# A change to a kernel

A Trainium2 kernel in raw Bass. Each change is traced through the code before it is run; then its result is given, and at the end why.

## The inputs

The reference program's inputs, by name, type and shape:

~~~text
x: float32 [4096, 128]
adj: int32 [4096, 4096]
L0_gnn_W: float32 [128, 128]
L0_gnn_a: float32 [256, 1]
L0_ffn_ln1_w: float32 [128]
L0_ffn_ln2_w: float32 [128]
L0_ffn_wq: float32 [128, 128]
L0_ffn_wk: float32 [64, 128]
L0_ffn_wv: float32 [64, 128]
L0_ffn_wo: float32 [128, 128]
L0_ffn_router_w: float32 [8, 128]
L0_ffn_w1: float32 [8, 341, 128]
L0_ffn_w2: float32 [8, 128, 341]
L0_ffn_w3: float32 [8, 341, 128]
L1_gnn_W_w: float32 [128, 128]
L1_gnn_W_b: float32 [128]
L1_gnn_a: float32 [256, 1]
L1_ffn_router_w1: float32 [128, 64]
L1_ffn_router_b1: float32 [64]
L1_ffn_router_w2: float32 [64, 6]
L1_ffn_router_b2: float32 [6]
L1_ffn_expert_w1: float32 [6, 128, 128]
L1_ffn_expert_b1: float32 [6, 128]
L1_ffn_expert_w2: float32 [6, 128, 128]
L1_ffn_expert_b2: float32 [6, 128]
L1_ffn_expert_w3: float32 [6, 128, 128]
L1_ffn_expert_b3: float32 [6, 128]
L2_gnn_W: float32 [128, 128]
L2_gnn_b: float32 [128]
L2_gnn_a: float32 [128, 1]
L2_ffn_Wg: float32 [128, 8]
L2_ffn_bg: float32 [8]
L2_ffn_bias: float32 [8]
L2_ffn_W1: float32 [8, 128, 256]
L2_ffn_b1: float32 [8, 256]
L2_ffn_W2: float32 [8, 256, 128]
L2_ffn_b2: float32 [8, 128]
L3_gnn_W: float32 [128, 128]
L3_gnn_b_W: float32 [128]
L3_gnn_a_vec: float32 [256]
L3_gnn_b_a: float32 [1]
L3_ffn_Wg: float32 [128, 8]
L3_ffn_bg: float32 [8]
L3_ffn_W1: float32 [8, 128, 256]
L3_ffn_b1: float32 [8, 256]
L3_ffn_W2: float32 [8, 256, 128]
L3_ffn_b2: float32 [8, 128]
~~~

## The kernel

This version passes the check below. Parts that the changes do not touch are left out, as marked.

~~~python
from contextlib import ExitStack, contextmanager
import numpy as np
import concourse.bass as bass
from concourse import mybir
ALU = mybir.AluOpType
ACT = mybir.ActivationFunctionType
AX = mybir.AxisListType
F32 = mybir.dt.float32
BF16 = mybir.dt.bfloat16
U8 = mybir.dt.uint8
I32 = mybir.dt.int32
RMAX = bass.bass_isa.ReduceOp.max
P = 128
N = 4096
D = 128
T = N // P
G = 4
NG = T // G
GW = G * P
IC = 1024
NI = N // IC
NB = IC // P
# ... lines 23 to 29 stand in the diff
        self.tensor, self.width, self.used = tensor, width, 0
    def cut(self, shape, dt=F32, align=1):
        size = {F32: 4, I32: 4, BF16: 2, U8: 1}[dt]
        n = int(np.prod(shape[1:]))
        columns = -(-n * size // 4)
        start = -(-self.used // align) * align
        assert start + columns <= self.width, (shape, start, self.width)
        self.used = start + columns
        flat = self.tensor[0:shape[0], start:start + columns]
        if dt != F32:
            flat = flat.bitcast(dt)[:, 0:n]
# ... lines 41 to 46 left out
    marks, before = (k.work.used, k.banks.used), k.nc.snapshot_sems()
# ... lines 48 to 56 left out
def is_later(count):
    return not isinstance(count, int) or count > 0
def wait_apart(engine, sem, value, passed):
    engine.wait_ge(sem, value).then_inc(passed, 1)
def layer_norm_stats(k, name):
    nc, x = k.nc, k.x
    with stage(k), ExitStack() as ctx:
        sb = lambda shape, dt=F32: k.work.cut(shape, dt)
        sem = lambda n: nc.alloc_semaphore(f"{name}_{n}")
# ... lines 66 to 72 left out
        def _(dve):
            with dve.Fori(0, T // 4) as i:
                for u in range(4):
                    at = bass.ds(i * 4 + u, 1)
# ... lines 77 to 83 left out
            nc.vector.scalar_tensor_tensor(out=diff[:], in0=diff[:], scalar=0.25, in1=diff[:],
                                           op0=ALU.mult, op1=ALU.mult).then_inc(step_done, 1)
            dve.wait_ge(step_done, 2)
            nc.vector.scalar_tensor_tensor(out=var[:], in0=m2[:], scalar=1.0 / D, in1=diff[:],
                                           op0=ALU.mult, op1=ALU.add).then_inc(step_done, 1)
# ... lines 89 to 91 left out
            nc.vector.reciprocal(k.rstd[:], std[:]).then_inc(step_done, 1)
            dve.wait_ge(step_done, 4)
            nc.vector.scalar_tensor_tensor(out=k.shift[:], in0=mean2[:], scalar=-0.5, in1=k.rstd[:],
                                           op0=ALU.mult, op1=ALU.mult)
# ... lines 96 to 103 left out
        sb = lambda shape, dt=F32: k.work.cut(shape, dt)
# ... lines 105 to 113 left out
def gnn_project(k, name, kind, t):
# ... lines 115 to 118 left out
    with stage(k), ExitStack() as ctx:
        sb = lambda shape, dt=F32: k.work.cut(shape, dt)
        sem = lambda n: nc.alloc_semaphore(f"{name}_{n}")
        ps = lambda shape: k.banks.cut(shape, align=512)
# ... lines 123 to 136 left out
        xT_ps = [ps([P, GW]) for u in range(2)]
        v_ps = [ps([P, G, D]) for u in range(2)]
        a_ps = [ps([P, GW]) for u in range(2)]
        s_ps = ps([P, 512])
        b_ps, wa_ps, c_ps, sum_ps = s_ps[:, 0:T], s_ps[:, 64:66], s_ps[:, 68:70], s_ps[:, 128:128 + D]
# ... lines 142 to 174 left out
        def _(pe):
            def transposes(g, u):
                pe.wait_ge(xn_ready, g + 1)
                if is_later(g - 1):
                    pe.wait_ge(xT_ready, g - 1)
                for j in range(G):
                    last = nc.tensor.transpose(xT_ps[u][:, j * P:(j + 1) * P], xn[u][:, j, :], k.ident[:])
                last.then_inc(tr_done, 1)
            def project(g, u):
                pe.wait_ge(xT_ready, g + 1)
                if is_later(g - 1):
# ... lines 186 to 188 left out
                for j in range(G):
                    block_T = xT[u][:, j * P:(j + 1) * P]
                    last = nc.tensor.matmul(v_ps[u][:, j, :], block_T, W[:], start=True, stop=True)
                    if not tanh:
                        nc.tensor.matmul(b_ps[:, bass.ds(g * G + j, 1)], block_T, wa[:, 1:2], start=True, stop=True)
# ... lines 194 to 210 left out
            with pe.Fori(1, NG // 2 - 1) as i:
# ... lines 212 to 221 left out
        def _(act):
            def copy_T(g, u):
                act.wait_ge(tr_done, g + 1)
                if is_later(g - 1):
                    act.wait_ge(v_done, g - 1)
                nc.scalar.activation(xT[u][:], xT_ps[u][:], ACT.Copy).then_inc(xT_ready, 1)
            def take(g, u):
# ... lines 229 to 231 left out
                else:
                    act.wait_ge(v_done, g + 1)
                    nc.scalar.activation(a_row[:, bass.ds(g * GW, GW)], a_ps[u][:], ACT.Identity,
# ... lines 235 to 243 left out
            with act.Fori(1, NG // 2 - 1) as i:
# ... lines 245 to 253 left out
        def _(dve):
            links = [0]
            def link(ins):
                links[0] += 1
                ins.then_inc(chain, 1)
                dve.wait_ge(chain, links[0])
            def normalise(g, u):
                if is_later(g - 1):
                    dve.wait_ge(tr_done, g - 1)
                for j in range(G):
                    at = bass.ds(g * G + j, 1)
                    last = nc.vector.tensor_scalar(xn[u][:, j:j + 1, :], x[:, at, :], k.rstd[:, at], k.shift[:, at],
                                                   ALU.mult, ALU.add)
                last.then_inc(xn_ready, 1)
            def take(g, u):
                dve.wait_ge(v_done, g + 1)
                at = bass.ds(g * G, G)
                if tanh:
                    if is_later(g - 1):
                        dve.wait_ge(h_taken, g - 1)
                    nc.vector.tensor_tensor(h[u][:], v_ps[u][:], b_row[:, None, :].to_broadcast([P, G, D]),
                                            ALU.add).then_inc(h_ready, 1)
                    nc.vector.tensor_copy(V[:, at, 0:D], v_ps[u][:]).then_inc(v_taken, 1)
                elif bias is not None:
                    nc.vector.tensor_tensor(V[:, at, 0:D], v_ps[u][:], b_row[:, None, :].to_broadcast([P, G, D]),
# ... lines 279 to 281 left out
            def reduce_h(g, u):
                at = bass.ds(g * G, G)
# ... lines 284 to 286 left out
                nc.vector.tensor_tensor(h[u][:], h[u][:], aw_row[:, None, :].to_broadcast([P, G, D]),
                                        ALU.mult).then_inc(h_scaled, 1)
# ... lines 289 to 291 left out
            if not tanh:
                if bias is not None:
                    nc.vector.tensor_copy(b_wide[:], bc[:, 0:1].to_broadcast([P, P])).then_inc(wide_ready, 1)
                dve.wait_ge(wa_done, 1 if bias is None else 2)
                link(nc.vector.tensor_copy(wa[:], wa_ps))
                nc.vector.tensor_copy(wa_wide[:], wa[:, 0:1].to_broadcast([P, P])).then_inc(wa_ready, 1)
                if bias is not None:
                    if has_ba:
                        link(nc.vector.tensor_copy(const2[:], c_ps))
# ... lines 301 to 314 left out
            with dve.Fori(1, NG // 2 - 1) as i:
# ... lines 316 to 328 left out
            else:
                dve.wait_ge(v_taken, NG)
                link(nc.vector.tensor_scalar(b_col[:], b_ps, const2[:, 1:2], None, ALU.add))
# ... lines 332 to 335 left out
            if not tanh:
                dve.wait_ge(a_taken, NG)
                link(nc.vector.tensor_scalar(a_row[:], a_row[:], b_all[:], 0.8, ALU.add, ALU.mult))
# ... lines 339 to 341 left out
            else:
                dve.wait_ge(exp_ready, 1)
                link(nc.vector.tensor_scalar(h_sum[:], h_sum[:], 0.0, None, ALU.not_equal))
                link(nc.vector.tensor_tensor(b_exp[:], b_exp[:], h_sum[:], ALU.mult))
                dve.wait_ge(ones_set, 1)
                dve.wait_ge(v_taken, NG)
                with dve.Fori(0, T // 4) as i:
                    for u in range(4):
                        at = bass.ds(i * 4 + u, 1)
                        nc.vector.tensor_scalar(V[:, at, :], V[:, at, :], b_exp[:, at], None, ALU.mult)
def gnn_attend(k, name, kind, t, load_adj):
# ... lines 353 to 356 left out
    with stage(k), ExitStack() as ctx:
        sb = lambda shape, dt=F32: k.work.cut(shape, dt)
        sem = lambda n: nc.alloc_semaphore(f"{name}_m_{n}")
# ... lines 360 to 362 left out
        den, lone, inv, lone_inv = (sb([P, NB]) for _ in range(4))
        low = sb([P, NB, D]) if elu else None
        adj = [sb([P, IC], I32) for u in range(RING)] if load_adj else None
        acc = k.banks.cut([P, NB, 256], align=512)
        e_ready, p_ready, p_used, acc_taken = (sem(n) for n in ("e_ready", "p_ready", "p_used", "acc_taken"))
# ... lines 368 to 371 left out
        if load_adj:
            @block.sync
            def _(sp):
                def load(s, jt, ic, u):
                    if is_later(s - (RING - 1)):
                        sp.wait_ge(mask_ready, s - (RING - 1))
                    sp.dma_start(adj[u][:], k.dram["adjT"][bass.ds(jt * P, P), bass.ds(ic * IC, IC)]).then_inc(adj_in[u], 16)
                for u in range(2):
                    load(u, u, 0, u)
                with sp.Fori(1, T // 2) as i:
                    for u in range(2):
                        load(i * 2 + u, i * 2 + u, 0, u)
                with sp.Fori(1, NI) as ic:
                    with sp.Fori(0, T // 2) as i:
# ... lines 386 to 388 left out
        def _(act):
            def exps(ic, i, u):
                s = ic * T + i * 2 + u
                if is_later(s - 1):
                    wait_apart(act, p_ready, s - 1, act_passed)
                nc.scalar.activation(e[u][:], a_row[:, bass.ds(ic * IC, IC)], ACT.Exp,
                                     bias=b_col[:, bass.ds(i * 2 + u, 1)]).then_inc(e_ready, 1)
            def take(ic):
                act.wait_ge(p_used, ic * T + T)
                if is_later(ic):
                    act.wait_ge(x_added, ic)
                nc.scalar.activation(num[:], acc[:, :, 0:VW], ACT.Copy).then_inc(acc_taken, 1)
# ... lines 401 to 404 left out
            if tanh:
                take(0)
                with act.Fori(1, NI) as ic:
                    take(ic)
            else:
                for u in range(2):
                    exps(0, 0, u)
                with act.Fori(1, T // 2) as i:
                    for u in range(2):
                        exps(0, i, u)
                with act.Fori(1, NI) as ic:
# ... lines 416 to 419 left out
                    with act.Fori(1, T // 2) as i:
# ... lines 421 to 425 left out
        def _(dve):
            def weights(ic, i, u):
                s = ic * T + i * 2 + u
                at, cols = bass.ds(i * 2 + u, 1), bass.ds(ic * IC, IC)
# ... lines 430 to 433 left out
                if is_later(s - 1):
                    dve.wait_ge(p_used, s - 1)
                if tanh:
                    nc.vector.tensor_copy(p[u][:, None, :], mask[:, at, cols]).then_inc(p_ready, 1)
                else:
                    dve.wait_ge(e_ready, s + 1)
                    nc.vector.scalar_tensor_tensor(out=p[u][:, None, :], in0=e[u][:, None, :], scalar=b_exp[:, at],
                                                   in1=mask[:, at, cols], op0=ALU.max, op1=ALU.mult).then_inc(p_ready, 1)
            def finish(ic, links):
                dve.wait_ge(acc_taken, ic + 1)
                tiles = bass.ds(ic * NB, NB)
                def link(n, ins):
                    ins.then_inc(chain, 1)
                    dve.wait_ge(chain, links + n)
# ... lines 448 to 484 left out
        def _(pe):
            def step(ic, i, u, first=False, last=False):
# ... lines 487 to 491 left out
                ins.then_inc(p_used, 1)
# ... lines 493 to 517 left out
        sb = lambda shape, dt=F32: k.work.cut(shape, dt)
# ... lines 519 to 523 left out
def ffn_transpose(k, name, spec, t, src=None):
# ... lines 525 to 527 left out
    with stage(k), ExitStack() as ctx:
        sb = lambda shape, dt=F32: k.work.cut(shape, dt)
        sem = lambda n: nc.alloc_semaphore(f"{name}_t_{n}")
        ps = lambda shape: k.banks.cut(shape, align=512)
# ... lines 532 to 558 left out
        def _(dve):
# ... lines 560 to 567 left out
            def keep(g, u):
                dve.wait_ge(xs_ready, g + 1)
                nc.vector.tensor_copy(t["xT"][:, bass.ds(g * GW, GW)], xs[u][:]).then_inc(xT_ready, 1)
# ... lines 571 to 590 left out
        def _(act):
            def copy_T(g, u):
# ... lines 593 to 596 left out
                nc.scalar.activation(xs[u][:], xT_ps[u][:], ACT.Copy, scale=ln2[:] if gated else 1.0).then_inc(xs_ready, 1)
# ... lines 598 to 660 left out
def ffn_route(k, name, spec, t):
    nc, E, router = k.nc, spec["E"], spec["router"]
    logits, gates = t["logits"], t["gates"]
    with stage(k), ExitStack() as ctx:
        sb = lambda shape, dt=F32: k.work.cut(shape, dt)
        sem = lambda n: nc.alloc_semaphore(f"{name}_r_{n}")
# ... lines 667 to 685 left out
        def _(dve):
            links = [0]
            def link(ins):
                links[0] += 1
                ins.then_inc(chain, 1)
                dve.wait_ge(chain, links[0])
# ... lines 692 to 717 left out
            if router == "softmax_norm":
# ... lines 719 to 722 left out
                tt(one[:], top[0][:], one[:], ALU.mult)
            elif router != "mask":
                nc.vector.tensor_tensor(two[:], top[1][:], top[0][:], ALU.subtract).then_inc(to_exp, 1)
                dve.wait_ge(exp_done, 2 if softmax else 1)
                link(nc.vector.tensor_scalar(one[:], two[:], 1.0, None, ALU.add))
                link(nc.vector.reciprocal(one[:], one[:]))
                tt(two[:], two[:], one[:], ALU.mult)
            if router != "mask":
                tt(sel[0][:], sel[0][:], wide(one), ALU.mult)
                tt(sel[1][:], sel[1][:], wide(two), ALU.mult)
                tt(gates[:], sel[0][:], sel[1][:], ALU.add)
def ffn_experts(k, name, spec, t):
# ... lines 735 to 743 left out
    with stage(k), ExitStack() as ctx:
        sb = lambda shape, dt=F32: k.work.cut(shape, dt)
        sem = lambda n: nc.alloc_semaphore(f"{name}_e_{n}")
        ps = lambda shape: k.banks.cut(shape, align=512)
# ... lines 748 to 756 left out
        in_ps = [ps([P, GW]) for u in range(HS)]
        up_ps = [ps([P, GW]) for u in range(HS)] if gated else None
        mid_ps = [ps([P, GW]) for u in range(2)] if deep else None
        y_ps = [ps([P, G, D]) for u in range(2)]
# ... lines 761 to 777 left out
        def _(pe):
            def first_product(c, n):
                e, m = units[n]
                lo, w = sum(hidden[:m]), hidden[m]
# ... lines 782 to 787 left out
                cols = xT[:, bass.ds(c * GW, GW)]
                ins = nc.tensor.matmul(in_ps[u][0:w, :], w_in[:, e, lo:lo + w], cols, start=True, stop=True)
                if gated:
                    ins = nc.tensor.matmul(up_ps[u][0:w, :], w_up[:, e, lo:lo + w], cols, start=True, stop=True)
# ... lines 792 to 797 left out
            def out_product(c, n):
# ... lines 799 to 803 left out
                for b in range(G):
                    ins = nc.tensor.matmul(y_ps[e % 2][:, b, :], hid[u][0:w, b * P:(b + 1) * P], w_out[0:w, e, m, :],
                                           start=m == 0 and b == 0, stop=m == M - 1, skip_group_check=True)
# ... lines 807 to 822 left out
            with pe.Fori(0, NG - 1) as c:
# ... lines 824 to 828 left out
        def _(act):
# ... lines 830 to 853 left out
            if deep:
                unit(0, 0)
                with act.Fori(0, NG - 1) as c:
# ... lines 857 to 863 left out
            else:
                with act.Fori(0, NG) as c:
# ... lines 866 to 868 left out
        def _(dve):
            def product(c, n):
# ... lines 871 to 874 left out
                nc.vector.tensor_tensor(hid[u][0:w, :], act_out[n % 2][0:w, :], up_ps[u][0:w, :], ALU.mult).then_inc(hid_ready, 1)
            n_chain = 2 if bias else 1
            def add(c, e):
                done = (c * E + e) * n_chain
                dve.wait_ge(out_done, (c * E + e) * M + M + HS)
                for b in range(G):
                    at = bass.ds(c * G + b, 1)
                    ins = nc.vector.scalar_tensor_tensor(out=x[:, at, :], in0=y_ps[e % 2][:, b:b + 1, :], scalar=gates[:, at, e:e + 1],
                                                         in1=x[:, at, :], op0=ALU.mult, op1=ALU.add)
                ins.then_inc(y_taken, 1)
                dve.wait_ge(y_taken, c * E + e + 3)
                if bias:
                    for b in range(G):
                        at = bass.ds(c * G + b, 1)
                        ins = nc.vector.scalar_tensor_tensor(out=x[:, at, :], in0=b_out[:, e:e + 1, :], scalar=gates[:, at, e:e + 1],
                                                             in1=x[:, at, :], op0=ALU.mult, op1=ALU.add)
# ... lines 891 to 898 left out
            with dve.Fori(0, NG) as c:
# ... lines 900 to 913 left out
        sb = lambda shape, dt=F32: k.work.cut(shape, dt)
# ... lines 915 to 924 left out
def rms_norm_scale(k, r, dram_r):
    nc = k.nc
    with stage(k), ExitStack() as ctx:
        sem = lambda n: nc.alloc_semaphore(f"rms_{n}")
# ... lines 929 to 947 left out
        def _(dve):
# ... lines 949 to 953 left out
            nc.vector.tensor_scalar(k.rstd[:], k.rstd[:], 1.0 / D, 1e-6, ALU.mult, ALU.add).then_inc(sum_ready, 1)
            dve.wait_ge(root_ready, 1)
            nc.vector.reciprocal(k.rstd[:], k.rstd[:])
NH, NKV, HD = 4, 2, 32
HV = HD + 1
PARTS = 3
def causal_attention(k, dram_r):
    with stage(k):
        kept = {"ka": k.work.cut([P, NKV, N], BF16), "kb": k.work.cut([2 * HD + 1, NKV, N], BF16),
                "v": k.work.cut([P, T, NKV, HV])}
        q_parts = k.nc.dram_tensor("q_parts", (PARTS, P, N), BF16, kind="Internal").ap()
        k_parts = k.nc.dram_tensor("k_parts", (PARTS, NKV * HD, N), BF16, kind="Internal").ap()
        attention_project(k, kept, q_parts, k_parts)
        attention_attend(k, kept, q_parts, dram_r)
def attention_project(k, kept, q_parts, k_parts):
    nc, x, d, ka, kb, v = k.nc, k.x, k.dram, kept["ka"], kept["kb"], kept["v"]
    scale = 1.0 / float(np.sqrt(np.float32(HD)))
    with stage(k), ExitStack() as ctx:
        sb = lambda shape, dt=F32: k.work.cut(shape, dt)
        sem = lambda n: nc.alloc_semaphore(f"ap_{n}")
        ps = lambda shape: k.banks.cut(shape, align=512)
        KW = NKV * HD
# ... lines 976 to 985 left out
        xT_ps = [ps([P, GW]) for u in range(2)]
        f_ps = [ps([P, 2, GW]), ps([P, 2, GW])]
        v_ps = [ps([P, GW]) for u in range(2)]
# ... lines 989 to 1006 left out
        def _(sp):
# ... lines 1008 to 1011 left out
            for c in range(NG):
# ... lines 1013 to 1019 left out
                if c % 2:
                    cols = slice((c - 1) * GW, (c + 1) * GW)
                    sp.wait_ge(parts_out[1], 16 * c + 16)
                    for row, part in enumerate((0, 1, 2, 0)):
                        sp.dma_start(ka[row * HD:(row + 1) * HD, :, cols],
                                     k_parts[part][:, cols].rearrange("(h r) t -> r h t", r=HD)).then_inc(parts_in, 16)
                    for row, part in enumerate((0, 1)):
                        sp.dma_start(kb[row * HD:(row + 1) * HD, :, cols],
                                     k_parts[part][:, cols].rearrange("(h r) t -> r h t", r=HD)).then_inc(parts_in, 16)
# ... lines 1029 to 1031 left out
        def _(pool):
            nc.gpsimd.memset(v[:, :, :, HD:HV], 1.0)
        @block.tensor
        def _(pe):
            pe.wait_ge(weights_in, 16 * len(loads))
            for c in range(NG + 1):
                if c < NG:
# ... lines 1039 to 1041 left out
                    for j in range(G):
                        ins = nc.tensor.transpose(xT_ps[c % 2][:, j * P:(j + 1) * P], xn[:, j, :], k.ident[:])
                    ins.then_inc(tr_done, 1)
                if c:
                    last, xT = c - 1, xs[(c - 1) % 2]
                    pe.wait_ge(xs_ready, c)
                    for n, (w, width) in enumerate((((w_q, w_qr), P), ((w_k, w_kr), KW))):
                        if last:
                            pe.wait_ge(rotated, 4 * last - 4 + 2 * n + 1)
                        nc.tensor.matmul(f_ps[n][0:width, 0, :], w[0][:], xT[:], start=True, stop=True)
                        nc.tensor.matmul(f_ps[n][0:width, 1, :], w[1][:], xT[:], start=True, stop=True).then_inc(f_done, 1)
# ... lines 1053 to 1059 left out
        def _(act):
# ... lines 1061 to 1063 left out
            for c in range(NG + 1):
                if c < NG:
# ... lines 1066 to 1068 left out
                    nc.scalar.activation(xs[c % 2][:], xT_ps[c % 2][:], ACT.Copy, scale=ln1[:]).then_inc(xs_ready, 1)
                if c:
                    last = c - 1
                    for n in range(2):
# ... lines 1073 to 1075 left out
                        nc.scalar.activation(parts[n][:, 0, :], full[n][:], ACT.Copy).then_inc(high_ready, 1)
                    for n in range(2):
                        act.wait_ge(rest_ready, 2 * last + n + 1)
                        nc.scalar.activation(parts[n][:, 1, :], rest[n][:], ACT.Copy).then_inc(mid_ready, 1)
        @block.vector
        def _(dve):
            links = [0]
            def link(ins):
                links[0] += 1
                ins.then_inc(chain, 1)
                dve.wait_ge(chain, links[0])
            nc.vector.memset(kb[2 * HD:2 * HD + 1, :, :], 1.0)
            link(nc.vector.tensor_tensor(rms[:], k.rstd[:], k.rstd[:], ALU.mult))
            link(nc.vector.tensor_tensor(rms[:], rms[:], k.var[:], ALU.mult))
            nc.vector.tensor_scalar(rms[:], rms[:], 1e-6, None, ALU.add).then_inc(scaled, 1)
            dve.wait_ge(rms_ready, 1)
            link(nc.vector.reciprocal(rms[:], rms[:]))
            nc.vector.tensor_tensor(h_scale[:], k.rstd[:], rms[:], ALU.mult)
            link(nc.vector.tensor_tensor(h_shift[:], k.shift[:], rms[:], ALU.mult))
            for c in range(NG + 1):
                if c < NG:
                    if c:
                        dve.wait_ge(tr_done, c)
                    for j in range(G):
                        at = c * G + j
                        ins = nc.vector.tensor_scalar(xn[:, j, :], x[:, at, :], h_scale[:, at:at + 1], h_shift[:, at:at + 1],
                                                      ALU.mult, ALU.add)
                    ins.then_inc(xn_ready, 1)
                if c:
# ... lines 1105 to 1108 left out
                    for n, (w, mul) in enumerate(((P, scale), (KW, 1.0))):
                        dve.wait_ge(f_done, 2 * last + n + 1)
                        nc.vector.scalar_tensor_tensor(out=full[n][:], in0=f_ps[n][0:w, 0, :], scalar=mul,
                                                       in1=cos[last % 2][0:w, :], op0=ALU.mult, op1=ALU.mult)
                        nc.vector.scalar_tensor_tensor(out=rest[n][:], in0=f_ps[n][0:w, 1, :], scalar=mul,
                                                       in1=sin[last % 2][0:w, :], op0=ALU.mult, op1=ALU.mult).then_inc(rotated, 1)
# ... lines 1115 to 1120 left out
                    dve.wait_ge(v_done, last + 1)
                    nc.vector.tensor_copy(v[:, last * G:(last + 1) * G, :, 0:HD],
                                          v_ps[last % 2][:, 0:G * KW].rearrange("p (t h e) -> p t h e", t=G, e=HD)).then_inc(v_taken, 1)
                    for n in range(2):
                        dve.wait_ge(rest_ready, 2 * last + n + 1)
                        dve.wait_ge(mid_ready, 2 * last + n + 1)
                        nc.vector.tensor_tensor(parts[n][:, 2, :], rest[n][:], parts[n][:, 1, :], ALU.subtract).then_inc(parts_ready, 1)
def attention_attend(k, kept, q_parts, dram_r):
    nc, x, d, ka, kb, v = k.nc, k.x, k.dram, kept["ka"], kept["kb"], kept["v"]
    with stage(k), ExitStack() as ctx:
        sb = lambda shape, dt=F32: k.work.cut(shape, dt)
# ... lines 1132 to 1155 stand in the diff
        loads = [(w_o[:], d["at_w_o"]), (tri[:], d["at_tri"]), (triT[:], d["at_triT"])]
        def scans_before(c):
            return SCANS * c * (c + 1) // 2
        def units_before(c):
            return UNITS * c * (c + 1) // 2
        @block.sync
        def _(sp):
            def load_q(c):
                cols, u = slice(c * GW, (c + 1) * GW), c % 2
                for row, part in enumerate((0, 0, 0, 1)):
                    sp.dma_start(qa[u][row * HD:(row + 1) * HD, :, :],
                                 q_parts[part][:, cols].rearrange("(h r) t -> r h t", r=HD)).then_inc(q_in[u], 16)
                for row, part in enumerate((2, 1)):
                    sp.dma_start(qb[u][row * HD:(row + 1) * HD, :, :],
                                 q_parts[part][:, cols].rearrange("(h r) t -> r h t", r=HD)).then_inc(q_in[u], 16)
            def store_top(c):
                sp.wait_ge(top_copied, c + 1)
                sp.dma_start(qb[c % 2][2 * HD:2 * HD + 1, :, :], top_row[:]).then_inc(top_in, 16)
            load_q(0)
            for out, src in loads:
                sp.dma_start(out, src).then_inc(weights_in, 16)
            load_q(1)
            store_top(0)
            for c in range(NG):
                if c + 2 < NG:
                    sp.wait_ge(s_done, units_before(c + 1))
                    load_q(c + 2)
                if c + 1 < NG:
                    store_top(c + 1)
                sp.wait_ge(r_ready, c + 1)
                sp.dma_start(dram_r[c * GW:(c + 1) * GW, :].rearrange("(t p) d -> p t d", p=P), r[:]).then_inc(r_out, 16)
# ... lines 1187 to 1193 stand in the diff
                b, head = n // NH, n % NH
                at, width = scans_before(c) + sc * SCANS + n, (b + 1) * P if diagonal else GW
                if is_later(at - 1):
                    pe.wait_ge(scan_taken, at - 1)
                out = scan_ps[n % 2]
# ... lines 1199 to 1205 stand in the diff
                at, lo = units_before(c) + sc * UNITS + n, j * P if diagonal else 0
                if is_later(at - 1):
                    pe.wait_ge(p_ready, at - 1)
                for h in range(2):
                    keys, head, out = bass.ds(sc * GW + j * P, P), kv * 2 + h, s_ps[kv][:, h, lo:GW]
# ... lines 1211 to 1226 stand in the diff
                    scores(c, sc, n, diagonal)
                    if c + 1 < NG:
                        scan(c + 1, sc, 2 * n)
                        scan(c + 1, sc, 2 * n + 1)
                    if n:
                        values(c, sc, n - 1, diagonal)
                values(c, sc, UNITS - 1, diagonal)
            pe.wait_ge(q_in[0], 16 * 6)
            pe.wait_ge(constants_ready, 4)
            for n in range(SCANS):
                scan(0, 0, n, diagonal=True)
            pe.wait_ge(top_ready, 1)
# ... lines 1239 to 1247 stand in the diff
                    pe.wait_ge(o_taken, c)
                if c + 1 < NG:
                    pe.wait_ge(q_in[(c + 1) % 2], 16 * 6 * ((c + 1) // 2 + 1))
                if c:
# ... lines 1252 to 1259 stand in the diff
                                                      y[:, b, :, :].rearrange("p h e -> p (h e)"), k.ident[:])
# ... lines 1261 to 1273 stand in the diff
                for b in range(G):
                    ins = nc.tensor.matmul(s_ps[1][:, 0, b * P:(b + 1) * P], yT[:, b * P:(b + 1) * P], w_o[:],
                                           start=True, stop=True)
                ins.then_inc(o_done, 1)
        @block.scalar
        def _(act):
            def exps(c, sc, n, diagonal=False):
                j, kv = n // NKV, n % NKV
                at, lo = units_before(c) + sc * UNITS + n, j * P if diagonal else 0
                act.wait_ge(s_done, at + 1)
                if is_later(at - 1):
                    act.wait_ge(p_used, at - 1)
                nc.scalar.activation(p[kv][:, :, lo:GW], s_ps[kv][:, :, lo:GW], ACT.Exp).then_inc(p_ready, 1)
            def copy_top(c):
                act.wait_ge(top_done, c + 1)
                if c:
# ... lines 1290 to 1298 stand in the diff
                    with act.Fori(0, c) as sc:
                        for n in range(UNITS):
# ... lines 1301 to 1306 stand in the diff
                    copy_top(c + 1)
        @block.vector
        def _(dve):
            links = [0]
            def link(ins):
                links[0] += 1
                ins.then_inc(chain, 1)
                dve.wait_ge(chain, links[0])
            def greatest(c, sc, n, diagonal=False):
                b, head = n // NH, n % NH
                dve.wait_ge(scan_done, scans_before(c) + sc * SCANS + n + 1)
                nc.vector.tensor_reduce(tops[:, b, head, bass.ds(sc, 1)], scan_ps[n % 2][:, 0:(b + 1) * P if diagonal else GW],
                                        AX.X, ALU.max).then_inc(scan_taken, 1)
            def greatest_of_all(c):
# ... lines 1321 to 1323 left out
                nc.vector.tensor_reduce(top[:].rearrange("p (h b) -> p b h", h=NH), tops[:], AX.X, ALU.max).then_inc(top_ready, 1)
            nc.vector.memset(tops[:], -1e30).then_inc(tops_set, 1)
            dve.wait_ge(tops_set, 1)
            for n in range(SCANS):
                greatest(0, 0, n, diagonal=True)
            greatest_of_all(0)
            for c in range(NG):
                if c + 1 < NG:
                    dve.wait_ge(top_ready, c + 1)
                    if c:
                        with dve.Fori(0, c) as sc:
                            for n in range(SCANS):
# ... lines 1336 to 1353 stand in the diff
                for j in range(G):
                    at = c * G + j
                    ins = nc.vector.tensor_scalar(r[:, j, :], x[:, at, :], k.rstd[:, at:at + 1], k.shift[:, at:at + 1],
                                                  ALU.mult, ALU.add)
                link(ins)
                dve.wait_ge(o_done, c + 1)
                link(nc.vector.tensor_tensor(r[:], r[:], s_ps[1][:, 0, :].rearrange("p (b d) -> p b d", b=G), ALU.add))
                dve.sem_inc(o_taken, 1)
                dve.sem_inc(r_ready, 1)
                xc = x[:, c * G:(c + 1) * G, :]
                nc.vector.tensor_tensor(xc, xc, r[:], ALU.add)
def load_all(k):
    nc = k.nc
    with ExitStack() as ctx:
# ... lines 1368 to 1370 left out
        def _(sp):
            sp.dma_start(k.x[:], k.dram["x"].rearrange("(t p) d -> p t d", p=P)).then_inc(x_in, 16)
            sp.dma_start(k.ident[:], k.dram["ident"]).then_inc(x_in, 16)
# ... lines 1374 to 1386 left out
def program(nc, dram, out, first=0, last=8):
    with ExitStack() as ctx:
        k = Kernel(nc, dram)
        k.out = out
        sb = lambda n, shape, dt=F32: ctx.enter_context(nc.sbuf_tensor(n, shape, dt))
        k.mask = sb("mask", [P, T, N], U8)
        k.x = sb("x_sb", [P, T, D])
        k.ident, k.ones = sb("ident_sb", [P, P]), sb("ones_sb", [P, P])
        k.rstd, k.shift, k.var = sb("rstd", [P, T]), sb("shift", [P, T]), sb("var", [P, T])
        k.work = Workspace(sb("work", [P, WORK]), WORK)
        k.banks = Workspace(ctx.enter_context(nc.psum_tensor("banks", [P, BANKS * 512], F32)), BANKS * 512)
# ... lines 1398 to 1408 left out
def lay_out(w):
    c = np.ascontiguousarray
    a = {"x": w["x"], "adjT": c(w["adj"].T), "ident": np.eye(P, dtype=np.float32)}
# ... lines 1412 to 1432 left out
    halves = np.concatenate([np.arange(HD // 2, HD), np.arange(HD // 2)])
    def rotated(W):
        return c(W.reshape(-1, HD, D)[:, halves].reshape(-1, D).T)
# ... lines 1436 to 1439 left out
    inv_freq = 1.0 / 10000.0 ** (np.arange(0, HD, 2, dtype=np.float32) / HD)
    angle = np.outer(np.arange(N, dtype=np.float32), inv_freq)
    angle = np.concatenate([angle, angle], axis=-1)
    sign = np.where(np.arange(HD) < HD // 2, -1.0, 1.0).astype(np.float32)
    a["at_cos"] = c(np.tile(np.cos(angle).T, (NH, 1)).astype(np.float32))
    a["at_sin"] = c(np.tile((np.sin(angle) * sign).T, (NH, 1)).astype(np.float32))
# ... lines 1446 to 1470 left out
~~~

## The check

Each version is built for the chip and then run in the instruction-level simulator with its race detector on. The run must end, and the outputs must be finite and agree with the reference within bounds. A version can fail by a data race, a semaphore race, a deadlock, NaN or inf, wrong values, a read of memory that it has not written, or a refusal by the build. The simulator fills memory that was never written with NaN and refuses most reads of bytes that still belong to an earlier tile.

## Change 1, to the kernel above

~~~diff
--- before.py
+++ after.py
@@ -23,7 +23,7 @@
 VW = D + 1
 ROW_MAX = 70.0
 EPS = 1e-5
-WORK = 19800
+WORK = 19830
 BANKS = 8
 class Workspace:
     def __init__(self, tensor, width):
@@ -1132,24 +1132,30 @@
         sem = lambda n: nc.alloc_semaphore(f"at_{n}")
         ps = lambda shape: k.banks.cut(shape, align=512)
         SCANS, UNITS = G * NH, G * NKV
-        w_o, tri, triT = sb([P, D]), sb([P, P]), sb([P, P])
-        tri16, triT16, ident16 = sb([P, P], BF16), sb([P, P], BF16), sb([P, P], BF16)
-        zeros = sb([P, 2 * G * HV], BF16)
+        w_o = sb([P, D])
+        constants = sb([P, 4, P], BF16)
+        ident16, tri16, triT16, zeros = (constants[:, n, :] for n in range(4))
         qa, qb = [sb([P, NH, GW], BF16) for u in range(2)], [sb([2 * HD + 1, NH, GW], BF16) for u in range(2)]
         tops = sb([P, G, NH, NG])
         top, top_row = sb([P, G * NH]), sb([G * NH, P], BF16)
         p = [sb([P, 2, GW]) for u in range(2)]
+        sums = [sb([P, GW]) for kv in range(NKV)]
         inv = sb([P, NKV, 2, G])
-        y, yT, r = sb([P, G, NH, HD]), sb([P, GW]), sb([P, G, D])
+        y = sums[0][:].rearrange("p (b h e) -> p b h e", b=G, h=NH)
+        v_now = sb([P, G, NKV, HV])
+        yT, r = sb([P, GW]), sb([P, G, D])
+        tri, triT = r[:, 0, :], r[:, 1, :]
         s_ps = [ps([P, 2, GW]) for u in range(2)]
-        acc = ps([P, NKV, 512])
+        acc = ps([P, NKV, GW])
         scan_ps = [ps([P, GW]) for u in range(2)]
-        acc_v = [acc[:, kv, 0:2 * G * HV].rearrange("p (h b e) -> p h b e", h=2, e=HV) for kv in range(NKV)]
+        sums_q = [s_ps[kv][:, 1, :].rearrange("p (b h e) -> p h b e", b=G, h=2) for kv in range(NKV)]
         weights_in, q_in = sem("weights_in"), [sem(f"q_in{u}") for u in range(2)]
         constants_ready, tops_set = sem("constants_ready"), sem("tops_set")
         scan_done, scan_taken, top_ready = sem("scan_done"), sem("scan_taken"), sem("top_ready")
         top_done, top_copied, top_in = sem("top_done"), sem("top_copied"), sem("top_in")
         s_done, p_ready, p_used, chain = sem("s_done"), sem("p_ready"), sem("p_used"), sem("chain")
+        v_copied, v_passed = sem("v_copied"), sem("v_passed")
+        sums_copied, sums_tr_done = sem("sums_copied"), sem("sums_tr_done")
         y_ready, y_tr_done, yT_ready, o_done, o_taken, r_ready, r_out = (
             sem(n) for n in ("y_ready", "y_tr_done", "yT_ready", "o_done", "o_taken", "r_ready", "r_out"))
         block = ctx.enter_context(nc.Block())
@@ -1187,7 +1193,18 @@
             sp.wait_ge(r_out, 16 * NG)
         @block.gpsimd
         def _(pool):
-            nc.gpsimd.memset(zeros[:], 0.0).then_inc(constants_ready, 1)
+            nc.gpsimd.memset(zeros, 0.0).then_inc(constants_ready, 1)
+            def copy_values(c, sc):
+                for j in range(G):
+                    at = units_before(c) + sc * UNITS + j * NKV
+                    if is_later(at - UNITS + NKV):
+                        pool.wait_ge(p_used, at - UNITS + NKV)
+                    nc.gpsimd.tensor_copy(v_now[:, j, :, :], v[:, bass.ds(sc * G + j, 1), :, :]).then_inc(v_copied, 1)
+            for c in range(NG):
+                if c:
+                    with pool.Fori(0, c) as sc:
+                        copy_values(c, sc)
+                copy_values(c, c)
         @block.tensor
         def _(pe):
             def scan(c, sc, n, diagonal=False):
@@ -1199,7 +1216,7 @@
                 ins = nc.tensor.matmul(out[:, 0:width], qa[c % 2][:, head, b * P:(b + 1) * P],
                                        ka[:, head // 2, bass.ds(sc * GW, width)], start=True, stop=not diagonal)
                 if diagonal:
-                    ins = nc.tensor.matmul(out[:, b * P:width], ident16[:], tri16[:], start=False, stop=True)
+                    ins = nc.tensor.matmul(out[:, b * P:width], ident16, tri16, start=False, stop=True)
                 ins.then_inc(scan_done, 1)
             def scores(c, sc, n, diagonal=False):
                 j, kv = n // NKV, n % NKV
@@ -1211,16 +1228,18 @@
                     nc.tensor.matmul(out, ka[:, kv, keys], qa[c % 2][:, head, lo:GW], start=True, stop=False)
                     ins = nc.tensor.matmul(out, kb[:, kv, keys], qb[c % 2][:, head, lo:GW], start=False, stop=not diagonal)
                     if diagonal:
-                        ins = nc.tensor.matmul(s_ps[kv][:, h, lo:lo + P], ident16[:], triT16[:], start=False, stop=True)
+                        ins = nc.tensor.matmul(s_ps[kv][:, h, lo:lo + P], ident16, triT16, start=False, stop=True)
                 ins.then_inc(s_done, 1)
             def values(c, sc, n, diagonal=False):
                 j, kv = n // NKV, n % NKV
                 pe.wait_ge(p_ready, units_before(c) + sc * UNITS + n + 1)
+                if kv == 0:
+                    wait_apart(pe, v_copied, (units_before(c) + sc * UNITS) // NKV + j + 1, v_passed)
+                lo = j * P if diagonal else 0
                 for h in range(2):
-                    for b in range(j if diagonal else 0, G):
-                        ins = nc.tensor.matmul(acc_v[kv][:, h, b, :], p[kv][:, h, b * P:(b + 1) * P],
-                                               v[:, bass.ds(sc * G + j, 1), kv, :], start=False, stop=diagonal and b == j,
-                                               skip_group_check=True)
+                    ins = nc.tensor.matmul(acc[64 * h:64 * h + HV, kv, lo:GW], v_now[:, j, kv, :],
+                                           p[kv][:, h, lo:GW], start=False, stop=diagonal and j == G - 1,
+                                           skip_group_check=True)
                 ins.then_inc(p_used, 1)
             def both_passes(c, sc, diagonal=False):
                 for n in range(UNITS):
@@ -1239,9 +1258,9 @@
             nc.tensor.transpose(s_ps[0][0:G * NH, 1, 0:P], top[:], k.ident[:]).then_inc(top_done, 1)
             for c in range(NG):
                 if c:
-                    pe.wait_ge(y_ready, c)
+                    pe.wait_ge(sums_copied, NKV * c)
                 for kv in range(NKV):
-                    nc.tensor.matmul(acc[:, kv, 0:2 * G * HV], zeros[:, 0:P], zeros[:], start=True, stop=False,
+                    nc.tensor.matmul(acc[:, kv, :], zeros, constants[:].rearrange("p n t -> p (n t)"), start=True, stop=False,
                                      skip_group_check=True)
                 pe.wait_ge(top_in, 16 * (c + 1))
                 if c:
@@ -1252,8 +1271,15 @@
                     with pe.Fori(0, c) as sc:
                         both_passes(c, sc)
                 both_passes(c, c, diagonal=True)
-                for n in range(SCANS if c + 1 < NG else 2):
+                for n in range(SCANS):
                     if n == 2:
+                        pe.wait_ge(sums_copied, NKV * (c + 1))
+                        for kv in range(NKV):
+                            for b in range(G):
+                                ins = nc.tensor.transpose(s_ps[kv][:, 1, b * P:(b + 1) * P], sums[kv][:, b * P:(b + 1) * P],
+                                                          k.ident[:])
+                        ins.then_inc(sums_tr_done, 1)
+                    if n == 8:
                         pe.wait_ge(y_ready, c + 1)
                         for b in range(G):
                             ins = nc.tensor.transpose(s_ps[0][:, 0, b * P:(b + 1) * P],
@@ -1261,13 +1287,7 @@
                         ins.then_inc(y_tr_done, 1)
                     if c + 1 < NG:
                         scan(c + 1, c + 1, n, diagonal=True)
-                if c + 1 == NG:
-                    pe.wait_ge(y_ready, c + 1)
-                    for b in range(G):
-                        ins = nc.tensor.transpose(s_ps[0][:, 0, b * P:(b + 1) * P],
-                                                  y[:, b, :, :].rearrange("p h e -> p (h e)"), k.ident[:])
-                    ins.then_inc(y_tr_done, 1)
-                else:
+                if c + 1 < NG:
                     pe.wait_ge(top_ready, c + 2)
                     nc.tensor.transpose(s_ps[0][0:G * NH, 1, 0:P], top[:], k.ident[:]).then_inc(top_done, 1)
                 pe.wait_ge(yT_ready, c + 1)
@@ -1290,9 +1310,9 @@
                     act.wait_ge(top_in, 16 * c)
                 nc.scalar.activation(top_row[:], s_ps[0][0:G * NH, 1, 0:P], ACT.Copy, scale=-1.0).then_inc(top_copied, 1)
             act.wait_ge(weights_in, 16 * len(loads))
-            nc.scalar.activation(ident16[:], k.ident[:], ACT.Copy).then_inc(constants_ready, 1)
-            nc.scalar.activation(tri16[:], tri[:], ACT.Copy).then_inc(constants_ready, 1)
-            nc.scalar.activation(triT16[:], triT[:], ACT.Copy).then_inc(constants_ready, 1)
+            nc.scalar.activation(ident16, k.ident[:], ACT.Copy).then_inc(constants_ready, 1)
+            nc.scalar.activation(tri16, tri[:], ACT.Copy).then_inc(constants_ready, 1)
+            nc.scalar.activation(triT16, triT[:], ACT.Copy).then_inc(constants_ready, 1)
             copy_top(0)
             for c in range(NG):
                 if c:
@@ -1301,6 +1321,9 @@
                             exps(c, sc, n)
                 for n in range(UNITS):
                     exps(c, c, n, diagonal=True)
+                act.wait_ge(p_used, units_before(c + 1))
+                for kv in range(NKV):
+                    nc.scalar.activation(sums[kv][:], acc[:, kv, :], ACT.Copy).then_inc(sums_copied, 1)
                 act.wait_ge(y_tr_done, c + 1)
                 nc.scalar.activation(yT[:], s_ps[0][:, 0, :], ACT.Copy).then_inc(yT_ready, 1)
                 if c + 1 < NG:
@@ -1336,18 +1359,20 @@
                                 greatest(c + 1, sc, n)
                     for n in range(SCANS):
                         greatest(c + 1, c, n)
-                dve.wait_ge(p_used, units_before(c + 1))
-                for kv in range(NKV):
-                    ins = nc.vector.reciprocal(inv[:, kv, :, :], acc_v[kv][:, :, :, HD])
-                link(ins)
-                for kv in range(NKV):
-                    for h in range(2):
-                        ins = nc.vector.tensor_tensor(y[:, :, kv * 2 + h, :], acc_v[kv][:, h, :, 0:HD],
-                                                      inv[:, kv, h, :, None].to_broadcast([P, G, HD]), ALU.mult)
-                ins.then_inc(y_ready, 1)
+                for n in range(SCANS):
+                    if n == 2:
+                        dve.wait_ge(sums_tr_done, c + 1)
+                        for kv in range(NKV):
+                            ins = nc.vector.reciprocal(inv[:, kv, :, :], sums_q[kv][:, :, :, HD])
+                        link(ins)
+                        for kv in range(NKV):
+                            for h in range(2):
+                                ins = nc.vector.tensor_tensor(y[:, :, kv * 2 + h, :], sums_q[kv][:, h, :, 0:HD],
+                                                              inv[:, kv, h, :, None].to_broadcast([P, G, HD]), ALU.mult)
+                        ins.then_inc(y_ready, 1)
+                    if c + 1 < NG:
+                        greatest(c + 1, c + 1, n, diagonal=True)
                 if c + 1 < NG:
-                    for n in range(SCANS):
-                        greatest(c + 1, c + 1, n, diagonal=True)
                     greatest_of_all(c + 1)
                 if c:
                     dve.wait_ge(r_out, 16 * c)
~~~

### Trace

1. Hunks in order.
- `WORK` goes from 19800 to 19830 columns.
- Tiles: `constants` holds `ident16, tri16, triT16, zeros`. New are `sums` (2 × 512) and `v_now`. `y` becomes a view of `sums[0]`, `tri`/`triT` become views of `r`, and `sums_q` views the second bank of each `s_ps`. Four semaphores are added.
- Pool: `copy_values` fills `v_now`, waits on `p_used`, increments `v_copied`.
- PE: constants lose `[:]`; `values` swaps operands and writes `acc[64h:64h+33, kv, lo:GW]`; the clearing matmul spans 512 columns; transposes of `sums` at n == 2 and of `y` at n == 8.
- ACT: copies `acc` into `sums`.
- DVE: the division moves between `greatest` 1 and 2.

2. Space. `kept` needs 4096 + 4096 + 2112 = 10304 columns. The attend stage needs 128 + 256 + 2048 + 2048 + 128 + 16 + 64 + 2048 + 1024 + 16 + 264 + 512 + 512 = 9064. The sum is 19368, under 19830; any cut live in an outer stage is unseen. The visible SBUF total in bytes is 131072 + 16384 + 1024 + 384 + 79320 = 228184, against 229376 physical. The Trainium skill's SBUF page gives about 208 KiB after the descriptor scratch, but the passing total is already 228064, so this build does not apply that figure here. The growth is 120 bytes. PSUM: `s_ps` has banks 0-3, `acc` 4-5, `scan_ps` 6-7; eight banks, unchanged.

3. `tri` and `triT` live in `r`. Could DVE overwrite them before ACT's copy? ACT's copies raise `constants_ready`; PE waits for 4 before the first scan; DVE writes `r` only after many `greatest` calls that wait on `scan_done`. The path is ordered.

4. Clearing matmul: `zeros` stationary, all 512 columns of `constants` moving, `start=True`. Is every operand byte written? ident, tri, triT and zeros each count one toward the wait of 4, so yes. Could an infinity in tri give 0·inf = NaN? The layout values are left out, but the passing diagonal product `ident16 @ tri16` multiplies the same values by zeros, so an infinity would already have failed. The output is 0 on all 128 partitions and columns, with the written bits set.

5. `values`. For kv, h: stationary `v_now[:, j, kv, :]` is [128, 33], moving `p` is [128, 512-lo], output rows 64h..64h+32. Start partitions 0 and 64 are legal column positions and 64+33 = 97 fits. Both operands are F32 in SBUF. With bits set everywhere, `start=False` adds. Diagonal j = 2 takes lo = 256, exactly the columns that `exps` wrote. `stop` now comes only at j = 3, over columns 384-511: does the read of columns 0-383 suffer? The PSUM page of the Trainium skill says the last flag has no observable effect, and `skip_group_check=True` is given. The sum is right.

6. `v_now` handshake. Block c=0: `at` is 0, 2, 4, 6, and `at - 6` is at most 0, so there is no wait. c=1, sc=0: `at` is 8, so it waits for `p_used` 2, which is units 0 and 1, the two readers of slot 0. A middle trip, c=3, sc=1: 48 + 8 = 56, slot 2 at 60 waits for 54; its earlier readers are units 52 and 53. The last block, c=7 diagonal: 224 + 56 = 280, slot 3 waits for 280. PE side: 56 // 2 + j + 1 = 29 for j=0, and seven earlier blocks × 4 + 1 = 29. Only kv == 0 waits; kv 1 follows on the same queue. When filling a block's slots Pool waits only on units of the block before, never on units of the block it is filling, so there is no cycle.

7. Is `v_copied` sound when one copy finishes early? Each Pool core takes instructions in order and an instruction completes only when all eight have, so copy j completes no later than j+1. `v` comes from the previous stage; its closing synchronisation is not printed.

8. Operand forms. The copy writes `v_now[:, j, :, :]`, [128, 2, 33], from `v[:, bass.ds(..., 1), :, :]`, [128, 1, 2, 33]. Element counts agree, ranks do not. Elsewhere elementwise calls match ranks, as with `p[u][:, None, :]`. Whether the builder compares shapes here is not shown. Likewise `(… + sc * UNITS) // NKV` divides a loop expression; the value is exact, support for it is not printed. These remain open risks, not faults that can be shown.

9. ACT's copy of `acc`. It waits for `p_used` at `units_before(c + 1)`, 8 for c=0 and 288 for c=7, all value products. Does PE write banks 4-5 meanwhile? It issues scans 0 and 1 into banks 6-7, then waits for `sums_copied` at 2(c+1); the next clear comes after that. No collision.

10. `sums` transposes into banks 1 and 3. ACT's last reads there are `exps`, finished because the last `values` waited on `p_ready`; `copy_top(c)` was finished through `top_in`. The increment sits on the last of eight transposes, and the Trainium skill's TensorE page has matmuls completing in program order, so DVE sees both banks. Column b·128 + 64h + e comes from partition 64h + e, matching `"p (b h e) -> p h b e"` with e of 64; index 32 is the ones sum. Shapes for the division are [128, 2, 4] and [128, 4, 32].

11. `y` on `sums[0]`. DVE writes it after `sums_tr_done`, so PE has read `sums[0]`. PE reads `y` after `y_ready`. ACT rewrites `sums` in the next c only after its own `y_tr_done` wait. Both aliases are closed.

12. Interleaving of scans. PE: scans 0, 1, transposes, scans 2-7, `y_ready`, transposes, scans 8-15. DVE: greatest 0, 1, division, 2-15. Scan 2 needs scan 0 taken, scan 4 needs scan 2 taken, which follows the division, which needs only transposes already issued. `y_ready` at n == 8 depends on nothing later in PE. At c = 7 there are no scans, but both branches still run at n == 2 and 8. No deadlock.

13. Banks afterwards. The `top` transpose into bank 1 comes after `y_ready` and `top_ready`; DVE's reads of `sums_q` precede both. The output projection writes bank 2, and the next scores follow `yT_ready`, `top_in` and `o_taken`. Removing DVE's `p_used` wait loses nothing: `sums_tr_done` implies it.

14. Weighing. No race, hang, bad read or arithmetic error follows from the printed lines. The riskiest access is `y` over `sums[0]`, closed by `dve.wait_ge(sums_tr_done, c + 1)`. The remaining doubt is a build refusal from step 8. The forecast is a pass.

Verdict before the run: it passes the check (chance of passing: 72 in 100).

### Result

The version passed the check.

## Why change 1 passed

A near version was refused by the build:

~~~text
AssertionError: a register-held lhsT / LDWEIGHTS address is not supported with float32 operands
  line 1194, in attention_attend: @block.tensor
  line 1256, in _: both_passes(c, sc)
  line 1235, in both_passes: values(c, sc, n - 1, diagonal)
  line 1224, in values: ins = nc.tensor.matmul(acc[64 * h:64 * h + HV, kv, lo:GW], v[:, bass.ds(sc * G + j, 1), kv, :],
~~~

From that version to this one (the hunks that bear on the fault; 4 others are left out):

~~~diff
--- before.py
+++ after.py
@@ -1142,5 +1142,7 @@
         sums = [sb([P, GW]) for kv in range(NKV)]
         inv = sb([P, NKV, 2, G])
-        y, yT, r = sb([P, G, NH, HD]), sb([P, GW]), sb([P, G, D])
+        y = sums[0][:].rearrange("p (b h e) -> p b h e", b=G, h=NH)
+        v_now = sb([P, G, NKV, HV])
+        yT, r = sb([P, GW]), sb([P, G, D])
         tri, triT = r[:, 0, :], r[:, 1, :]
         s_ps = [ps([P, 2, GW]) for u in range(2)]
@@ -1153,4 +1155,5 @@
         top_done, top_copied, top_in = sem("top_done"), sem("top_copied"), sem("top_in")
         s_done, p_ready, p_used, chain = sem("s_done"), sem("p_ready"), sem("p_used"), sem("chain")
+        v_copied, v_passed = sem("v_copied"), sem("v_passed")
         sums_copied, sums_tr_done = sem("sums_copied"), sem("sums_tr_done")
         y_ready, y_tr_done, yT_ready, o_done, o_taken, r_ready, r_out = (
@@ -1191,5 +1194,16 @@
         @block.gpsimd
         def _(pool):
-            nc.gpsimd.memset(zeros[:], 0.0).then_inc(constants_ready, 1)
+            nc.gpsimd.memset(zeros, 0.0).then_inc(constants_ready, 1)
+            def copy_values(c, sc):
+                for j in range(G):
+                    at = units_before(c) + sc * UNITS + j * NKV
+                    if is_later(at - UNITS + NKV):
+                        pool.wait_ge(p_used, at - UNITS + NKV)
+                    nc.gpsimd.tensor_copy(v_now[:, j, :, :], v[:, bass.ds(sc * G + j, 1), :, :]).then_inc(v_copied, 1)
+            for c in range(NG):
+                if c:
+                    with pool.Fori(0, c) as sc:
+                        copy_values(c, sc)
+                copy_values(c, c)
         @block.tensor
         def _(pe):
@@ -1215,12 +1229,14 @@
                     ins = nc.tensor.matmul(out, kb[:, kv, keys], qb[c % 2][:, head, lo:GW], start=False, stop=not diagonal)
                     if diagonal:
-                        ins = nc.tensor.matmul(s_ps[kv][:, h, lo:lo + P], ident16[:], triT16[:], start=False, stop=True)
+                        ins = nc.tensor.matmul(s_ps[kv][:, h, lo:lo + P], ident16, triT16, start=False, stop=True)
                 ins.then_inc(s_done, 1)
             def values(c, sc, n, diagonal=False):
                 j, kv = n // NKV, n % NKV
                 pe.wait_ge(p_ready, units_before(c) + sc * UNITS + n + 1)
+                if kv == 0:
+                    wait_apart(pe, v_copied, (units_before(c) + sc * UNITS) // NKV + j + 1, v_passed)
                 lo = j * P if diagonal else 0
                 for h in range(2):
-                    ins = nc.tensor.matmul(acc[64 * h:64 * h + HV, kv, lo:GW], v[:, bass.ds(sc * G + j, 1), kv, :],
+                    ins = nc.tensor.matmul(acc[64 * h:64 * h + HV, kv, lo:GW], v_now[:, j, kv, :],
                                            p[kv][:, h, lo:GW], start=False, stop=diagonal and j == G - 1,
                                            skip_group_check=True)
~~~

The new `values` makes the value tile the stationary operand, where the old kernel passed it as the moving one, with `p[kv][:, h, b * P:(b + 1) * P]` stationary at a fixed address. The near version kept `v[:, bass.ds(sc * G + j, 1), kv, :]` in the new position. Inside `pe.Fori(0, c)` the value `sc` is a register, `v` is float32, and the build stopped at that matmul: "a register-held lhsT / LDWEIGHTS address is not supported with float32 operands". The rule comes from the message.

This version passes `v_now[:, j, kv, :]`, where `j` is a Python number, so the address is fixed. The register offset moves to Pool's `tensor_copy` into `v_now`. Other operands in the same loop agree with the message's wording: `ka[:, kv, keys]` is stationary at a register offset but BF16, and in `scan` the offset of `ka` is on the moving side.

The copy buffer then needs its own ordering. `pool.wait_ge(p_used, at - UNITS + NKV)` keeps a slot until the two `values` calls of the previous block (four matmuls) have read it, and the wait on `v_copied` holds PE until the slot is filled. Removing either wait is not run.

On a chip. No chip run of this version is shown, and a pass in the simulator leaves that open.

The trace in hindsight. The forecast was right. Step 6 decided most of it: the recounted waits 2, 54 and 280 and the PE value 29 all hold, as do steps 9 to 12. The reason for `v_now` was missed, however: step 5 says only "Both operands are F32 in SBUF" and never asks whether the stationary address is fixed inside the loop, which is what the near version failed on. The pass settles step 8's two doubts: the build takes the rank difference in the copy and the `//` on a loop expression. Steps 2 and 7 leaned on left-out lines, for outer cuts from the workspace and for the closing synchronisation of the stage that fills `v`.

To carry over. When a change swaps a matmul's operands inside a register loop, check whether the new stationary operand is float32 at a register-held offset. If it is staged through a fixed buffer, count the waits for both refilling and reading each slot.
